# Start-up reordering: first-pair lead-in ahead of the A-table spread, table preparation moved to GpSimd, constant loads split

A Trainium2 kernel in raw Bass, reviewed for correctness before it was run.

## The reference

~~~python
import numpy as np
import jax
import jax.numpy as jnp
def _softmax(x, axis=-1):
    return jax.nn.softmax(x, axis=axis)
def _gelu(x):
    return jax.nn.gelu(x, approximate=True)
def _silu(x):
    return jax.nn.silu(x)
def _sigmoid(x):
    return jax.nn.sigmoid(x)
def _layernorm(x, axis=-1, eps=1e-05):
    m = jnp.mean(x, axis=axis, keepdims=True)
    v = jnp.var(x, axis=axis, keepdims=True)
    return (x - m) / jnp.sqrt(v + eps)
def _scatter_add(tgt, idx, src, axis=0):
    return tgt.at[idx].add(src)
def _segment_sum(src, seg, n):
    return jax.ops.segment_sum(src, seg, n)
kernel_name = 'mk_cond_resid_d2_seqx_r4_0ffcd6'
def setup_inputs(seed: int=0):
    np.random.seed(seed)
    _w = jnp.asarray
    def _rec_inputs():
        import jax
        import jax.numpy as jnp
        _rk = jax.random.key(seed)
        x = -0.000125 + 0.9999 * jax.random.normal(jax.random.fold_in(_rk, 1), (128, 64, 1024), jnp.float32)
        _lenS = 64 - jax.random.randint(jax.random.fold_in(_rk, 7), (128,), 0, max(1, 64 // 4) + 1, jnp.int32)
        _lenS2 = 64 - jax.random.randint(jax.random.fold_in(_rk, 8), (128,), 0, max(1, 64 // 4) + 1, jnp.int32)
        itok_B_3_7 = jax.random.randint(jax.random.fold_in(_rk, 11), (128,), 3, 8, jnp.int32)
        itok_B_0_15 = jax.random.randint(jax.random.fold_in(_rk, 12), (128,), 0, 16, jnp.int32)
        return (x, itok_B_3_7, itok_B_0_15)
    x, itok_B_3_7, itok_B_0_15 = _rec_inputs()
    def _L0_cond_setup():
        import jax, jax.numpy as jnp
        import numpy as np
        RANK = 16
        ALPHA = 16.0
        SCALING = ALPHA / RANK
        N_ADAPTERS = 8
        IN_F = 1024
        OUT_F = 1024
        BATCH = 4
        SEQ = 512
        key = jax.random.key(seed)
        kx, ka, kb, ki = jax.random.split(key, 4)
        x = jax.random.normal(kx, (BATCH, SEQ, IN_F), dtype=jnp.float32)
        A = jax.random.normal(ka, (N_ADAPTERS, OUT_F, RANK), dtype=jnp.float32) * 0.02
        B = jax.random.normal(kb, (N_ADAPTERS, RANK, IN_F), dtype=jnp.float32) * 0.02
        adapter_ids = jax.random.randint(ki, (BATCH,), 0, N_ADAPTERS, dtype=jnp.int32)
        return {'x': x, 'A': A, 'B': B, 'adapter_ids': adapter_ids}
    _L0_cond_all = _L0_cond_setup()
    _L0_cond_in = {k: v for k, v in _L0_cond_all.items() if k in ('A', 'B')}
    del _L0_cond_all
    def _L1_cond_setup():
        import jax, jax.numpy as jnp
        import numpy as np
        NUM_CONDITIONS = 16
        IN_CH = 64
        OUT_CH = 64
        B = 64
        T = 1024
        key = jax.random.key(seed)
        k_x, k_w, k_c = jax.random.split(key, 3)
        x = jax.random.normal(k_x, (B, IN_CH, T), dtype=jnp.float32)
        bound = float(np.sqrt(6.0 / IN_CH))
        weights = jax.random.uniform(k_w, (NUM_CONDITIONS, IN_CH, OUT_CH), dtype=jnp.float32, minval=-bound, maxval=bound)
        condition = jax.random.randint(k_c, (B,), 0, NUM_CONDITIONS, dtype=jnp.int64)
        return {'x': x, 'weights': weights, 'condition': condition}
    _L1_cond_all = _L1_cond_setup()
    _L1_cond_in = {k: v for k, v in _L1_cond_all.items() if k in ('weights',)}
    del _L1_cond_all
    return {'x': x, 'itok_B_3_7': itok_B_3_7, 'itok_B_0_15': itok_B_0_15, 'L0_cond_A': _L0_cond_in['A'], 'L0_cond_B': _L0_cond_in['B'], 'L1_cond_weights': _L1_cond_in['weights']}
def reference(x, itok_B_3_7, itok_B_0_15, L0_cond_A, L0_cond_B, L1_cond_weights):
    import jax
    import jax.numpy as jnp
    def _L0_cond_ref(x, A, B, adapter_ids):
        import jax, jax.numpy as jnp
        import numpy as np
        RANK = 16
        ALPHA = 16.0
        SCALING = ALPHA / RANK
        N_ADAPTERS = 8
        IN_F = 1024
        OUT_F = 1024
        BATCH = 4
        SEQ = 512
        B_sel = B[adapter_ids]
        A_sel = A[adapter_ids]
        Bx = jnp.einsum('bni,bri->bnr', x, B_sel)
        out = jnp.einsum('bnr,bor->bno', Bx, A_sel)
        return out * SCALING
    def _L1_cond_ref(x, weights, condition):
        import jax, jax.numpy as jnp
        import numpy as np
        NUM_CONDITIONS = 16
        IN_CH = 64
        OUT_CH = 64
        B = 64
        T = 1024
        W = weights[condition]
        return jnp.einsum('bct,bcd->bdt', x, W)
    x = x + _L0_cond_ref(x, L0_cond_A, L0_cond_B, itok_B_3_7)
    x = x + _L1_cond_ref(x, L1_cond_weights, itok_B_0_15)
    return x
_drawn_inputs = setup_inputs
def setup_inputs(seed=0):
    import zlib
    import numpy as np
    out = dict(_drawn_inputs(seed))
    spreads = {}
    factors = {}
    for name, (base, spread) in spreads.items():
        noise = np.random.default_rng([zlib.crc32(name.encode()), seed]).standard_normal(out[name].shape)
        drawn = base * np.exp(spread * noise) if base else spread * noise
        out[name] = jnp.asarray(drawn.astype(out[name].dtype))
    for name, factor in factors.items():
        out[name] = (out[name] * factor).astype(out[name].dtype)
    return out
~~~

## The kernel before

This version passed the check below.

~~~python
from contextlib import ExitStack
import concourse.bass as bass
from concourse import mybir
ALU = mybir.AluOpType
F32 = mybir.dt.float32
F32R = mybir.dt.float32r
I32 = mybir.dt.int32
P = 128
PAIR = 2
RING = 4
BANK = 512
SLOTS = 4
TILE_COLS = 32
def cond_resid_kernel(nc, x, adapter_id, mix_id, lora_a, lora_b, mix_w, ident, pair_mask, spread, low_rows, slot_part,
                      chunk_rows, out):
    batches, C, T = x.shape
    adapters, _, R = lora_a.shape
    mixes = mix_w.shape[0]
    pairs = batches // PAIR
    K = T // P
    H = T // BANK
    KH = K // H
    AH = adapters // H
    PART = P // PAIR
    assert C == PART and adapters * R == P and PAIR * SLOTS * R == P and PAIR * R == TILE_COLS
    assert pairs % RING == 0 and H == 2
    x_dram = x.rearrange("(n b) c t -> n (b c) t", b=PAIR)
    out_dram = out.rearrange("(n b) c t -> n (b c) t", b=PAIR)
    with ExitStack() as ctx:
        def sb(name, shape, dt=F32):
            return ctx.enter_context(nc.sbuf_tensor(name, shape, dt))
        def psum(name, shape):
            return ctx.enter_context(nc.psum_tensor(name, shape, F32))
        def sem(name):
            return ctx.enter_context(nc.semaphore(name))
        ids_ahead = (1, 2, 2)
        ids_top = (adapters, adapters, mixes)
        ids_raw = sb("ids_raw", [1, 2, batches], I32)
        ids = sb("ids", [1, 3, batches + 4], I32)
        identity = sb("identity", [P, P])
        pair_diag = sb("pair_diag", [P, P])
        spread_sb = sb("spread_sb", [P, P])
        low_sb = sb("low_sb", [P, 1])
        slot_sb = sb("slot_sb", [P, 2, P])
        chunk_sb = sb("chunk_sb", [P, K])
        pick_chunk = sb("pick_chunk", [P, K, 2, P], F32R)
        a_turned = sb("a_turned", [P, 2, T], F32R)
        a_rows = sb("a_rows", [P, adapters, K, R])
        b_rows = sb("b_rows", [P, T])
        b_table = sb("b_table", [P, K, adapters, R])
        a_table = sb("a_table", [P, adapters, T], F32R)
        w_full = sb("w_full", [P, mixes, C])
        x_sb = sb("x_sb", [P, RING, T])
        x_hi = sb("x_hi", [P, RING, T], F32R)
        x_lo = sb("x_lo", [P, RING, T], F32R)
        x_t = sb("x_t", [P, 2, K, P])
        b_pair = sb("b_pair", [P, 2, K, PAIR, R])
        w_pair = sb("w_pair", [P, 2, P])
        w_pair_parts = sb("w_pair_parts", [P, 2, 2, P], F32R)
        a_pair = sb("a_pair", [P, 2, T], F32R)
        bx_t = sb("bx_t", [P, P])
        bx = sb("bx", [P, P])
        v_hi = sb("v_hi", [P, P], F32R)
        v_pair = sb("v_pair", [P, 2, P], F32R)
        y_sb = sb("y_sb", [P, RING, T])
        ps_xt = psum("ps_xt", [P, 2, BANK])
        ps_out = psum("ps_out", [P, 2, H, BANK])
        ps_bx = psum("ps_bx", [P, BANK])
        ps_sv = psum("ps_sv", [P, 2, P])
        ps_s, ps_v = ps_sv[:, 0, :], ps_sv[:, 1, :]
        consts_loaded = sem("consts_loaded")
        ids_loaded = sem("ids_loaded")
        identity_loaded = sem("identity_loaded")
        ids_ready = sem("ids_ready")
        a_loaded = sem("a_loaded")
        b_loaded = sem("b_loaded")
        w_loaded = sem("w_loaded")
        zeroed = sem("zeroed")
        bt_turned = sem("bt_turned")
        bt_copied = sem("bt_copied")
        chunks_ready = sem("chunks_ready")
        at_turned = sem("at_turned")
        at_high = sem("at_high")
        at_low = sem("at_low")
        at_spread = sem("at_spread")
        at_copied = [sem("at_copied_act"), sem("at_copied_dve")]
        w_table = sem("w_table")
        x_loaded = [sem(f"x_loaded{s}") for s in range(RING)]
        xt_turned = sem("xt_turned")
        xt_copied = sem("xt_copied")
        bx_summed = sem("bx_summed")
        bx_masked = sem("bx_masked")
        bx_spread = sem("bx_spread")
        bx_copied = sem("bx_copied")
        v_made = sem("v_made")
        v_high = sem("v_high")
        v_split = sem("v_split")
        x_high = sem("x_high")
        x_low = sem("x_low")
        b_picked = sem("b_picked")
        w_picked = sem("w_picked")
        w_high = sem("w_high")
        w_split = sem("w_split")
        a_picked = sem("a_picked")
        w_used = sem("w_used")
        out_summed = sem("out_summed")
        y_copied = sem("y_copied")
        y_stored = [sem(f"y_stored{s}") for s in range(RING)]
        block = ctx.enter_context(nc.Block())
        def spread_bank(g):
            return ps_out[:, g // H % 2, g % H, :]
        def a_table_part(g):
            k, h = g // H, g % H
            return a_table[:, h * AH:(h + 1) * AH, :].rearrange("p n (o k) -> p k n o", k=K)[:, k, :, :]
        def past(eng, semaphore, count):
            if not isinstance(count, int) or count > 0:
                eng.wait_ge(semaphore, count)
        def turns(eng, step, ahead, first=1):
            def steps(turn, s):
                ids_of = {}
                def picked(user, t):
                    if user not in ids_of:
                        ids_of[user] = turn_ids(eng, user, turn, s)
                    return ids_of[user][t]
                for t in range(s, RING):
                    step(turn, t, picked)
            steps(-1, RING - ahead)
            for turn in range(first):
                steps(turn, 0)
            with eng.Fori(first, pairs // RING - 1) as turn:
                steps(turn, 0)
            steps(pairs // RING - 1, 0)
        def exists(turn, s):
            return not isinstance(turn, int) or 0 <= turn * RING + s < pairs
        def id_column(user):
            return ids_ahead[user] % 2 * PAIR
        def turn_ids(eng, user, turn, s):
            first = turn * RING + s + ids_ahead[user]
            steps = range(s, RING)
            if isinstance(turn, int):
                steps = [t for t in steps if exists(turn, t + ids_ahead[user])]
                first = turn * RING + min(steps, default=0) + ids_ahead[user]
            if not steps:
                return {}
            at = first * PAIR + id_column(user)
            _, values = nc.values_load_multi_w_load_instructions(
                ids[0:1, user, bass.ds(at, PAIR * len(steps))], engines=[eng.engine], min_val=0,
                max_val=ids_top[user] - 1, skip_runtime_bounds_check_because="the ids were clamped to the table")
            return {t: values[PAIR * i:PAIR * (i + 1)] for i, t in enumerate(steps)}
        @block.sync
        def _(sp):
            sp.dma_start(identity[:], ident).then_inc(identity_loaded, 16)
            sp.dma_start(a_rows[:].rearrange("p n k r -> p n (k r)"),
                         lora_a.rearrange("n (p k) r -> p n (k r)", k=K)).then_inc(a_loaded, 16)
            sp.dma_start(b_rows[:], lora_b.rearrange("n r i -> (n r) i")).then_inc(b_loaded, 16)
            def load(turn, s):
                if not exists(turn, s):
                    return
                n = turn * RING + s
                past(sp, xt_turned, H * (n - RING + 1))
                past(sp, x_low, n - RING + 1)
                sp.dma_start(x_sb[:, s % RING, :], x_dram[n]).then_inc(x_loaded[s % RING], 16)
            def store(turn, s):
                if not exists(turn, s):
                    return
                n = turn * RING + s
                past(sp, y_copied, H * (n + 1))
                sp.dma_start(out_dram[n], y_sb[:, s % RING, :]).then_inc(y_stored[s % RING], 16)
            def step(turn, s, _):
                load(turn, s + 3)
                store(turn, s - 1)
            turns(sp, step, 3)
            store(pairs // RING - 1, RING - 1)
            for s in range(RING):
                sp.wait_ge(y_stored[s], 16 * pairs // RING)
        @block.gpsimd
        def _(pool):
            def step(turn, s, _):
                n = turn * RING + s + 2
                if exists(turn, s + 2):
                    past(pool, x_high, n + 1)
                    past(pool, w_used, n - RING + 1)
                    q = (s + 2) % RING
                    nc.gpsimd.tensor_tensor(x_lo[:, q, :], x_sb[:, q, :], x_hi[:, q, :].bitcast(F32),
                                            ALU.subtract).then_inc(x_low, 1)
            turns(pool, step, 2)
        @block.scalar
        def _(act):
            for kind, source in enumerate((adapter_id, mix_id)):
                act.dma_start(ids_raw[0:1, kind, :], source.rearrange("(a b) -> a b", a=1)).then_inc(ids_loaded, 16)
            for dst, src in ((slot_sb, slot_part), (chunk_sb, chunk_rows), (pair_diag, pair_mask),
                             (spread_sb, spread), (low_sb, low_rows)):
                act.dma_start(dst[:], src).then_inc(consts_loaded, 16)
            for b in range(PAIR):
                act.dma_start(w_full[b * PART:(b + 1) * PART],
                              mix_w.rearrange("m c d -> c m d")).then_inc(w_loaded, 16)
            for h in range(H):
                act.wait_ge(at_turned, h + 1)
                nc.scalar.copy(a_turned[:, 0, h * BANK:(h + 1) * BANK], ps_out[:, 0, h, :]).then_inc(at_high, 1)
            for h in range(H):
                act.wait_ge(bt_turned, h + 1)
                nc.scalar.copy(b_table[:, h * KH:(h + 1) * KH].rearrange("p k n r -> p k (n r)"),
                               ps_xt[:, h, :].rearrange("p (k n) -> p k n", k=KH)).then_inc(bt_copied, 1)
            for g in range(0, H * K, 2):
                act.wait_ge(at_spread, g + 1)
                nc.scalar.copy(a_table_part(g), spread_bank(g)).then_inc(at_copied[0], 1)
            act.wait_ge(ids_ready, 3)
            act.wait_ge(w_table, PAIR)
            act.wait_ge(zeroed, 1)
            def pick_w(turn, s, picked):
                if not exists(turn, s):
                    return
                n = turn * RING + s
                chosen = picked(2, s - ids_ahead[2])
                past(act, v_made, n - 1)
                past(act, w_split, n - 1)
                for b in range(PAIR):
                    half = slice(b * PART, (b + 1) * PART)
                    last = nc.scalar.copy(w_pair[half, s % 2, half].rearrange("p (m d) -> p m d", m=1),
                                          w_full[half, bass.ds(chosen[b], 1), :])
                last.then_inc(w_picked, 1)
            def pick_b(turn, s, picked):
                if not exists(turn, s):
                    return
                n = turn * RING + s
                chosen = picked(1, s - ids_ahead[1])
                past(act, bx_summed, n - 1)
                for b in range(PAIR):
                    last = nc.scalar.copy(b_pair[:, s % 2, :, b, :].rearrange("p k (n r) -> p k n r", n=1),
                                          b_table[:, :, bass.ds(chosen[b], 1), :])
                last.then_inc(b_picked, 1)
            def copy_xt(turn, s, h):
                if not exists(turn, s):
                    return
                n = turn * RING + s
                past(act, xt_turned, H * n + h + 1)
                past(act, bx_summed, n - 1)
                nc.scalar.copy(x_t[:, s % 2, h * KH:(h + 1) * KH, :],
                               ps_xt[:, h, :].rearrange("p (k c) -> p k c", k=KH)).then_inc(xt_copied, 1)
            def copy_y(turn, s, h):
                if not exists(turn, s):
                    return
                n = turn * RING + s
                past(act, out_summed, H * n + h + 1)
                past(act, y_stored[s % RING], 16 * (turn + s // RING))
                nc.scalar.copy(y_sb[:, s % RING, h * BANK:(h + 1) * BANK],
                               ps_out[:, s % 2, h, :]).then_inc(y_copied, 1)
            def step(turn, s, picked):
                n = turn * RING + s
                copy_y(turn, s - 1, 0)
                if exists(turn, s):
                    past(act, bx_spread, n + 1)
                    past(act, v_made, n)
                    nc.scalar.copy(bx[:], ps_s).then_inc(bx_copied, 1)
                copy_xt(turn, s + 1, 0)
                copy_y(turn, s - 1, 1)
                if exists(turn, s):
                    past(act, v_made, n + 1)
                    past(act, v_split, n)
                    nc.scalar.copy(v_hi[:], ps_v).then_inc(v_high, 1)
                copy_xt(turn, s + 1, 1)
                pick_b(turn, s + 2, picked)
                pick_w(turn, s + 2, picked)
            turns(act, step, 2, first=2)
            for h in range(H):
                copy_y(pairs // RING - 1, RING - 1, h)
        @block.vector
        def _(dve):
            nc.vector.memset(w_pair[:], 0.0).then_inc(zeroed, 1)
            dve.wait_ge(consts_loaded, 5 * 16)
            for k in range(K):
                nc.vector.tensor_scalar(pick_chunk[:, k, :, :], slot_sb[:], chunk_sb[:, k:k + 1], None,
                                        ALU.mult).then_inc(chunks_ready, 1)
            for h in range(H):
                dve.wait_ge(at_high, h + 1)
                nc.vector.tensor_tensor(a_turned[:, 1, h * BANK:(h + 1) * BANK], ps_out[:, 0, h, :],
                                        a_turned[:, 0, h * BANK:(h + 1) * BANK].bitcast(F32),
                                        ALU.subtract).then_inc(at_low, 1)
            dve.wait_ge(ids_loaded, 2 * 16)
            for user in range(3):
                nc.vector.tensor_scalar(ids[0:1, user, id_column(user):id_column(user) + batches],
                                        ids_raw[0:1, user // 2, :], 0, ids_top[user] - 1,
                                        ALU.max, ALU.min).then_inc(ids_ready, 1)
            dve.wait_ge(identity_loaded, 16)
            dve.wait_ge(w_loaded, PAIR * 16)
            for b in range(PAIR):
                half = slice(b * PART, (b + 1) * PART)
                eye = identity[half, half].rearrange("p (m c) -> p m c", m=1).to_broadcast([PART, mixes, C])
                nc.vector.tensor_tensor(w_full[half], w_full[half], eye, ALU.add).then_inc(w_table, 1)
            for g in range(1, H * K, 2):
                dve.wait_ge(at_spread, g + 1)
                nc.vector.tensor_copy(a_table_part(g), spread_bank(g)).then_inc(at_copied[1], 1)
            dve.wait_ge(ids_ready, 3)
            for half in at_copied:
                dve.wait_ge(half, H * K // 2)
            def high_x(turn, s):
                if not exists(turn, s):
                    return
                n = turn * RING + s
                past(dve, x_loaded[s % RING], 16 * (turn + s // RING + 1))
                past(dve, w_used, n - RING + 1)
                nc.vector.tensor_copy(x_hi[:, s % RING, :], x_sb[:, s % RING, :]).then_inc(x_high, 1)
            def split_w(turn, s):
                if not exists(turn, s):
                    return
                n = turn * RING + s
                past(dve, w_picked, n + 1)
                past(dve, w_used, n - 1)
                hi, lo = w_pair_parts[:, s % 2, 0, :], w_pair_parts[:, s % 2, 1, :]
                nc.vector.tensor_copy(hi, w_pair[:, s % 2, :]).then_inc(w_high, 1)
                past(dve, w_high, n + 1)
                nc.vector.tensor_tensor(lo, w_pair[:, s % 2, :], hi.bitcast(F32), ALU.subtract).then_inc(w_split, 1)
            def pick_a(turn, s, picked):
                if not exists(turn, s):
                    return
                n = turn * RING + s
                chosen = picked(0, s - ids_ahead[0])
                past(dve, out_summed, H * (n - 1))
                for b in range(PAIR):
                    half = slice(b * PART, (b + 1) * PART)
                    last = nc.vector.tensor_copy(
                        a_pair[half, s % 2, :].rearrange("p (n t) -> p n t", n=1),
                        a_table[half, bass.ds(chosen[b], 1), :])
                last.then_inc(a_picked, 1)
            def split_v(turn, s):
                if not exists(turn, s):
                    return
                n = turn * RING + s
                past(dve, v_high, n + 1)
                past(dve, out_summed, H * (n - 1))
                nc.vector.scalar_tensor_tensor(out=v_pair[:, s % 2, :], in0=v_hi[:].bitcast(F32),
                                               scalar=low_sb[:, 0:1], in1=ps_v,
                                               op0=ALU.mult, op1=ALU.add).then_inc(v_split, 1)
            def mask_bx(turn, s):
                if not exists(turn, s):
                    return
                n = turn * RING + s
                past(dve, bx_summed, n + 1)
                past(dve, bx_spread, n)
                nc.vector.tensor_tensor(bx_t[:], ps_bx[:, 0:P], pair_diag[:], ALU.mult).then_inc(bx_masked, 1)
            def step(turn, s, picked):
                high_x(turn, s + 2)
                pick_a(turn, s + 1, picked)
                split_w(turn, s + 1)
                split_v(turn, s)
                mask_bx(turn, s + 1)
            turns(dve, step, 2)
        @block.tensor
        def _(pe):
            pe.wait_ge(identity_loaded, 16)
            pe.wait_ge(a_loaded, 16)
            for h in range(H):
                for n in range(AH):
                    last = nc.tensor.transpose(ps_out[:, 0, h, n * P:(n + 1) * P],
                                               a_rows[:, h * AH + n, :, :].rearrange("p k r -> p (k r)"),
                                               identity[:])
                last.then_inc(at_turned, 1)
            pe.wait_ge(b_loaded, 16)
            for h in range(H):
                for k in range(KH):
                    last = nc.tensor.transpose(ps_xt[:, h, k * P:(k + 1) * P],
                                               b_rows[:, (h * KH + k) * P:(h * KH + k + 1) * P], identity[:])
                last.then_inc(bt_turned, 1)
            pe.wait_ge(chunks_ready, K)
            pe.wait_ge(at_low, H)
            for g in range(H * K):
                k, h = g // H, g % H
                past(pe, at_copied[g % 2], g // 2 - 1)
                for part in range(2):
                    last = nc.tensor.matmul(spread_bank(g), pick_chunk[:, k, part, :],
                                            a_turned[:, part, h * BANK:(h + 1) * BANK],
                                            start=(part == 0), stop=(part == 1))
                last.then_inc(at_spread, 1)
            for half in at_copied:
                pe.wait_ge(half, H * K // 2)
            pe.wait_ge(bt_copied, H)
            def turn_x(turn, s, h):
                if not exists(turn, s):
                    return
                n = turn * RING + s
                if h == 0:
                    past(pe, x_loaded[s % RING], 16 * (turn + s // RING + 1))
                past(pe, xt_copied, H * (n - 1) + h + 1)
                for k in range(KH):
                    at = (h * KH + k) * P
                    last = nc.tensor.transpose(ps_xt[:, h, k * P:(k + 1) * P],
                                               x_sb[:, s % RING, at:at + P], identity[:])
                last.then_inc(xt_turned, 1)
            def sum_bx(turn, s, h):
                if not exists(turn, s):
                    return
                n = turn * RING + s
                if h == 0:
                    past(pe, b_picked, n + 1)
                    past(pe, bx_masked, n)
                past(pe, xt_copied, H * n + h + 1)
                for k in range(h * KH, (h + 1) * KH):
                    g = k % 4
                    last = nc.tensor.matmul(ps_bx[g * TILE_COLS:(g + 1) * TILE_COLS, 0:P],
                                            b_pair[:, s % 2, k, :, :].rearrange("p b r -> p (b r)"),
                                            x_t[:, s % 2, k, :], start=(h == 0), stop=(h == H - 1),
                                            tile_position=(0, g * TILE_COLS))
                if h == H - 1:
                    last.then_inc(bx_summed, 1)
            def spread_bx(turn, s):
                if not exists(turn, s):
                    return
                n = turn * RING + s
                past(pe, bx_masked, n + 1)
                past(pe, bx_copied, n)
                past(pe, v_split, n)
                nc.tensor.matmul(ps_s, bx_t[:], spread_sb[:], start=True, stop=True).then_inc(bx_spread, 1)
            def make_v(turn, s):
                if not exists(turn, s):
                    return
                n = turn * RING + s
                past(pe, bx_copied, n + 1)
                past(pe, w_picked, n + 1)
                nc.tensor.matmul(ps_v, bx[:], w_pair[:, s % 2, :], start=True, stop=True).then_inc(v_made, 1)
            def mix(turn, s, h):
                if not exists(turn, s):
                    return
                n = turn * RING + s
                if h == 0:
                    past(pe, w_split, n + 1)
                    past(pe, x_low, n + 1)
                past(pe, y_copied, H * (n - 2) + h + 1)
                cols = slice(h * BANK, (h + 1) * BANK)
                q = s % RING
                hi, lo = w_pair_parts[:, s % 2, 0, :], w_pair_parts[:, s % 2, 1, :]
                nc.tensor.matmul(ps_out[:, s % 2, h, :], hi, x_hi[:, q, cols], start=True, stop=False)
                nc.tensor.matmul(ps_out[:, s % 2, h, :], hi, x_lo[:, q, cols], start=False, stop=False)
                last = nc.tensor.matmul(ps_out[:, s % 2, h, :], lo, x_hi[:, q, cols], start=False, stop=False)
                if h == H - 1:
                    last.then_inc(w_used, 1)
            def add_adapter(turn, s, h):
                if not exists(turn, s):
                    return
                n = turn * RING + s
                if h == 0:
                    past(pe, v_split, n + 1)
                    past(pe, a_picked, n + 1)
                nc.tensor.matmul(ps_out[:, s % 2, h, :], v_pair[:, s % 2, :],
                                 a_pair[:, s % 2, h * BANK:(h + 1) * BANK],
                                 start=False, stop=True).then_inc(out_summed, 1)
            def step(turn, s, _):
                turn_x(turn, s + 1, 0)
                spread_bx(turn, s)
                mix(turn, s, 0)
                make_v(turn, s)
                turn_x(turn, s + 1, 1)
                mix(turn, s, 1)
                sum_bx(turn, s + 1, 0)
                sum_bx(turn, s + 1, 1)
                add_adapter(turn, s, 0)
                add_adapter(turn, s, 1)
            turns(pe, step, 1)
_INS = ["x", "itok_B_3_7", "itok_B_0_15", "L0_cond_A", "L0_cond_B", "L1_cond_weights"]
def kernel(**inputs):
    import numpy as _np
    import concourse.bacc as _bacc
    from concourse import mybir as _mybir
    from concourse.bass_utils import run_bass_kernel_spmd as _run
    named = {name: _np.ascontiguousarray(inputs[name]) for name in _INS}
    rank = named["L0_cond_A"].shape[2]
    row = _np.arange(P)
    batch_of_tile_row = row % TILE_COLS // rank
    batch_of_row = row // (P // PAIR)
    slot = row // rank % SLOTS
    named["ident"] = _np.eye(P, dtype=_np.float32)
    named["pair_mask"] = (batch_of_tile_row[:, None] == batch_of_row[None, :]).astype(_np.float32)
    named["spread"] = ((batch_of_tile_row[:, None] == batch_of_row[None, :])
                       & (row[:, None] % rank == row[None, :] % rank)).astype(_np.float32)
    named["low_rows"] = -(slot // 2)[:, None].astype(_np.float32)
    same_rank = row[:, None] % rank == row[None, :] % rank
    named["slot_part"] = _np.stack([same_rank & (slot[None, :] % 2 == part) for part in range(2)], 1).astype(_np.float32)
    named["chunk_rows"] = _np.repeat(_np.eye(P // rank, dtype=_np.float32), rank, axis=0)
    nc = _bacc.Bacc("TRN2", target_bir_lowering=False, num_devices=1)
    arrays, args = {}, []
    for name, a in named.items():
        arrays[f"in_{name}_dram"] = a
        args.append(nc.dram_tensor(f"in_{name}_dram", a.shape, _mybir.dt.from_np(a.dtype), kind="ExternalInput").ap())
    shape = named["x"].shape
    args.append(nc.dram_tensor("out_0_dram", shape, _mybir.dt.float32, kind="ExternalOutput").ap())
    cond_resid_kernel(nc, *args)
    r = _run(nc, [arrays], core_ids=[0])
    return r.results[0]["out_0_dram"]
~~~

## The change

The change shortens the kernel's start-up. The first pair's transposes, its rank-space product and its id-driven picks on ACT (`pick_b`, `pick_w`) run before the A-table is spread, so that work no longer queues behind the sixteen spread groups. Zeroing `w_pair` and adding the identity to `w_full` move from the Vector engine to GpSimd, the `w_full` loads move to the Sync queue, and the two constants needed first get a semaphore of their own. A small Scalar copy runs early so that the activation table is loaded before it is needed.

~~~diff
--- before.py
+++ after.py
@@ -35,8 +35,9 @@
             return ctx.enter_context(nc.semaphore(name))
         ids_ahead = (1, 2, 2)
         ids_top = (adapters, adapters, mixes)
         ids_raw = sb("ids_raw", [1, 2, batches], I32)
+        unread = sb("unread", [1, 1])
         ids = sb("ids", [1, 3, batches + 4], I32)
         identity = sb("identity", [P, P])
         pair_diag = sb("pair_diag", [P, P])
         spread_sb = sb("spread_sb", [P, P])
@@ -70,8 +71,9 @@
         ps_s, ps_v = ps_sv[:, 0, :], ps_sv[:, 1, :]
         consts_loaded = sem("consts_loaded")
         ids_loaded = sem("ids_loaded")
         identity_loaded = sem("identity_loaded")
+        slots_loaded = sem("slots_loaded")
         ids_ready = sem("ids_ready")
         a_loaded = sem("a_loaded")
         b_loaded = sem("b_loaded")
         w_loaded = sem("w_loaded")
@@ -114,23 +116,24 @@
             return a_table[:, h * AH:(h + 1) * AH, :].rearrange("p n (o k) -> p k n o", k=K)[:, k, :, :]
         def past(eng, semaphore, count):
             if not isinstance(count, int) or count > 0:
                 eng.wait_ge(semaphore, count)
-        def turns(eng, step, ahead, first=1):
-            def steps(turn, s):
-                ids_of = {}
-                def picked(user, t):
-                    if user not in ids_of:
-                        ids_of[user] = turn_ids(eng, user, turn, s)
-                    return ids_of[user][t]
-                for t in range(s, RING):
-                    step(turn, t, picked)
-            steps(-1, RING - ahead)
+        def turn_steps(eng, step, turn, s):
+            ids_of = {}
+            def picked(user, t):
+                if user not in ids_of:
+                    ids_of[user] = turn_ids(eng, user, turn, s)
+                return ids_of[user][t]
+            for t in range(s, RING):
+                step(turn, t, picked)
+        def lead_in(eng, step, ahead):
+            turn_steps(eng, step, -1, RING - ahead)
+        def turns(eng, step, first=1):
             for turn in range(first):
-                steps(turn, 0)
+                turn_steps(eng, step, turn, 0)
             with eng.Fori(first, pairs // RING - 1) as turn:
-                steps(turn, 0)
-            steps(pairs // RING - 1, 0)
+                turn_steps(eng, step, turn, 0)
+            turn_steps(eng, step, pairs // RING - 1, 0)
         def exists(turn, s):
             return not isinstance(turn, int) or 0 <= turn * RING + s < pairs
         def id_column(user):
             return ids_ahead[user] % 2 * PAIR
@@ -152,8 +155,11 @@
             sp.dma_start(identity[:], ident).then_inc(identity_loaded, 16)
             sp.dma_start(a_rows[:].rearrange("p n k r -> p n (k r)"),
                          lora_a.rearrange("n (p k) r -> p n (k r)", k=K)).then_inc(a_loaded, 16)
             sp.dma_start(b_rows[:], lora_b.rearrange("n r i -> (n r) i")).then_inc(b_loaded, 16)
+            for b in range(PAIR):
+                sp.dma_start(w_full[b * PART:(b + 1) * PART],
+                             mix_w.rearrange("m c d -> c m d")).then_inc(w_loaded, 16)
             def load(turn, s):
                 if not exists(turn, s):
                     return
                 n = turn * RING + s
@@ -168,45 +174,55 @@
                 sp.dma_start(out_dram[n], y_sb[:, s % RING, :]).then_inc(y_stored[s % RING], 16)
             def step(turn, s, _):
                 load(turn, s + 3)
                 store(turn, s - 1)
-            turns(sp, step, 3)
+            lead_in(sp, step, 3)
+            turns(sp, step)
             store(pairs // RING - 1, RING - 1)
             for s in range(RING):
                 sp.wait_ge(y_stored[s], 16 * pairs // RING)
         @block.gpsimd
         def _(pool):
+            nc.gpsimd.memset(w_pair[:], 0.0).then_inc(zeroed, 1)
+            pool.wait_ge(zeroed, 1)
+            pool.wait_ge(identity_loaded, 16)
+            pool.wait_ge(w_loaded, PAIR * 16)
+            for b in range(PAIR):
+                half = slice(b * PART, (b + 1) * PART)
+                eye = identity[half, half].rearrange("p (m c) -> p m c", m=1).to_broadcast([PART, mixes, C])
+                past(pool, w_table, b)
+                nc.gpsimd.tensor_tensor(w_full[half], w_full[half], eye, ALU.add).then_inc(w_table, 1)
             def step(turn, s, _):
                 n = turn * RING + s + 2
                 if exists(turn, s + 2):
                     past(pool, x_high, n + 1)
                     past(pool, w_used, n - RING + 1)
                     q = (s + 2) % RING
                     nc.gpsimd.tensor_tensor(x_lo[:, q, :], x_sb[:, q, :], x_hi[:, q, :].bitcast(F32),
                                             ALU.subtract).then_inc(x_low, 1)
-            turns(pool, step, 2)
+            pool.wait_ge(w_table, PAIR)
+            lead_in(pool, step, 2)
+            turns(pool, step)
         @block.scalar
         def _(act):
+            for dst, src in ((slot_sb, slot_part), (chunk_sb, chunk_rows)):
+                act.dma_start(dst[:], src).then_inc(slots_loaded, 16)
             for kind, source in enumerate((adapter_id, mix_id)):
                 act.dma_start(ids_raw[0:1, kind, :], source.rearrange("(a b) -> a b", a=1)).then_inc(ids_loaded, 16)
-            for dst, src in ((slot_sb, slot_part), (chunk_sb, chunk_rows), (pair_diag, pair_mask),
-                             (spread_sb, spread), (low_sb, low_rows)):
+            for dst, src in ((pair_diag, pair_mask), (spread_sb, spread), (low_sb, low_rows)):
                 act.dma_start(dst[:], src).then_inc(consts_loaded, 16)
-            for b in range(PAIR):
-                act.dma_start(w_full[b * PART:(b + 1) * PART],
-                              mix_w.rearrange("m c d -> c m d")).then_inc(w_loaded, 16)
+            act.wait_ge(identity_loaded, 16)
+            nc.scalar.copy(unread[:], identity[0:1, 0:1])
             for h in range(H):
                 act.wait_ge(at_turned, h + 1)
                 nc.scalar.copy(a_turned[:, 0, h * BANK:(h + 1) * BANK], ps_out[:, 0, h, :]).then_inc(at_high, 1)
             for h in range(H):
                 act.wait_ge(bt_turned, h + 1)
                 nc.scalar.copy(b_table[:, h * KH:(h + 1) * KH].rearrange("p k n r -> p k (n r)"),
                                ps_xt[:, h, :].rearrange("p (k n) -> p k n", k=KH)).then_inc(bt_copied, 1)
-            for g in range(0, H * K, 2):
-                act.wait_ge(at_spread, g + 1)
-                nc.scalar.copy(a_table_part(g), spread_bank(g)).then_inc(at_copied[0], 1)
             act.wait_ge(ids_ready, 3)
             act.wait_ge(w_table, PAIR)
+            act.wait_ge(bt_copied, H)
             act.wait_ge(zeroed, 1)
             def pick_w(turn, s, picked):
                 if not exists(turn, s):
                     return
@@ -260,15 +276,18 @@
                     nc.scalar.copy(v_hi[:], ps_v).then_inc(v_high, 1)
                 copy_xt(turn, s + 1, 1)
                 pick_b(turn, s + 2, picked)
                 pick_w(turn, s + 2, picked)
-            turns(act, step, 2, first=2)
+            lead_in(act, step, 2)
+            for g in range(0, H * K, 2):
+                act.wait_ge(at_spread, g + 1)
+                nc.scalar.copy(a_table_part(g), spread_bank(g)).then_inc(at_copied[0], 1)
+            turns(act, step, first=2)
             for h in range(H):
                 copy_y(pairs // RING - 1, RING - 1, h)
         @block.vector
         def _(dve):
-            nc.vector.memset(w_pair[:], 0.0).then_inc(zeroed, 1)
-            dve.wait_ge(consts_loaded, 5 * 16)
+            dve.wait_ge(slots_loaded, 2 * 16)
             for k in range(K):
                 nc.vector.tensor_scalar(pick_chunk[:, k, :, :], slot_sb[:], chunk_sb[:, k:k + 1], None,
                                         ALU.mult).then_inc(chunks_ready, 1)
             for h in range(H):
@@ -280,20 +299,8 @@
             for user in range(3):
                 nc.vector.tensor_scalar(ids[0:1, user, id_column(user):id_column(user) + batches],
                                         ids_raw[0:1, user // 2, :], 0, ids_top[user] - 1,
                                         ALU.max, ALU.min).then_inc(ids_ready, 1)
-            dve.wait_ge(identity_loaded, 16)
-            dve.wait_ge(w_loaded, PAIR * 16)
-            for b in range(PAIR):
-                half = slice(b * PART, (b + 1) * PART)
-                eye = identity[half, half].rearrange("p (m c) -> p m c", m=1).to_broadcast([PART, mixes, C])
-                nc.vector.tensor_tensor(w_full[half], w_full[half], eye, ALU.add).then_inc(w_table, 1)
-            for g in range(1, H * K, 2):
-                dve.wait_ge(at_spread, g + 1)
-                nc.vector.tensor_copy(a_table_part(g), spread_bank(g)).then_inc(at_copied[1], 1)
-            dve.wait_ge(ids_ready, 3)
-            for half in at_copied:
-                dve.wait_ge(half, H * K // 2)
             def high_x(turn, s):
                 if not exists(turn, s):
                     return
                 n = turn * RING + s
@@ -313,8 +320,10 @@
             def pick_a(turn, s, picked):
                 if not exists(turn, s):
                     return
                 n = turn * RING + s
+                if isinstance(turn, int) and n == 0:
+                    dve.wait_ge(ids_ready, 3)
                 chosen = picked(0, s - ids_ahead[0])
                 past(dve, out_summed, H * (n - 1))
                 for b in range(PAIR):
                     half = slice(b * PART, (b + 1) * PART)
@@ -334,18 +343,29 @@
             def mask_bx(turn, s):
                 if not exists(turn, s):
                     return
                 n = turn * RING + s
+                if isinstance(turn, int) and n == 0:
+                    dve.wait_ge(consts_loaded, 3 * 16)
                 past(dve, bx_summed, n + 1)
                 past(dve, bx_spread, n)
                 nc.vector.tensor_tensor(bx_t[:], ps_bx[:, 0:P], pair_diag[:], ALU.mult).then_inc(bx_masked, 1)
             def step(turn, s, picked):
-                high_x(turn, s + 2)
+                if not isinstance(turn, int) or turn >= 0:
+                    high_x(turn, s + 2)
                 pick_a(turn, s + 1, picked)
                 split_w(turn, s + 1)
                 split_v(turn, s)
                 mask_bx(turn, s + 1)
-            turns(dve, step, 2)
+            for s in range(2):
+                high_x(0, s)
+            for g in range(1, H * K, 2):
+                dve.wait_ge(at_spread, g + 1)
+                nc.vector.tensor_copy(a_table_part(g), spread_bank(g)).then_inc(at_copied[1], 1)
+            for half in at_copied:
+                dve.wait_ge(half, H * K // 2)
+            lead_in(dve, step, 1)
+            turns(dve, step)
         @block.tensor
         def _(pe):
             pe.wait_ge(identity_loaded, 16)
             pe.wait_ge(a_loaded, 16)
@@ -360,20 +380,8 @@
                 for k in range(KH):
                     last = nc.tensor.transpose(ps_xt[:, h, k * P:(k + 1) * P],
                                                b_rows[:, (h * KH + k) * P:(h * KH + k + 1) * P], identity[:])
                 last.then_inc(bt_turned, 1)
-            pe.wait_ge(chunks_ready, K)
-            pe.wait_ge(at_low, H)
-            for g in range(H * K):
-                k, h = g // H, g % H
-                past(pe, at_copied[g % 2], g // 2 - 1)
-                for part in range(2):
-                    last = nc.tensor.matmul(spread_bank(g), pick_chunk[:, k, part, :],
-                                            a_turned[:, part, h * BANK:(h + 1) * BANK],
-                                            start=(part == 0), stop=(part == 1))
-                last.then_inc(at_spread, 1)
-            for half in at_copied:
-                pe.wait_ge(half, H * K // 2)
             pe.wait_ge(bt_copied, H)
             def turn_x(turn, s, h):
                 if not exists(turn, s):
                     return
@@ -453,9 +461,22 @@
                 sum_bx(turn, s + 1, 0)
                 sum_bx(turn, s + 1, 1)
                 add_adapter(turn, s, 0)
                 add_adapter(turn, s, 1)
-            turns(pe, step, 1)
+            lead_in(pe, step, 1)
+            pe.wait_ge(chunks_ready, K)
+            pe.wait_ge(at_low, H)
+            for g in range(H * K):
+                k, h = g // H, g % H
+                past(pe, at_copied[g % 2], g // 2 - 1)
+                for part in range(2):
+                    last = nc.tensor.matmul(spread_bank(g), pick_chunk[:, k, part, :],
+                                            a_turned[:, part, h * BANK:(h + 1) * BANK],
+                                            start=(part == 0), stop=(part == 1))
+                last.then_inc(at_spread, 1)
+            for half in at_copied:
+                pe.wait_ge(half, H * K // 2)
+            turns(pe, step)
 _INS = ["x", "itok_B_3_7", "itok_B_0_15", "L0_cond_A", "L0_cond_B", "L1_cond_weights"]
 def kernel(**inputs):
     import numpy as _np
     import concourse.bacc as _bacc
~~~

## The check

The check is the build for the chip, then a run in the instruction-level simulator with its race detector on. The run must end, and the outputs must be finite and agree with the reference within bounds. The ways it can end:

A. it passes
B. a data race: two accesses to the same memory (SBUF, PSUM or DRAM) that nothing orders, a PSUM bank conflict among them
C. a semaphore race: a wait that different increments can meet, or an increment or clear that is not ordered with a wait and can change what the wait sees
D. deadlock or hang: instructions wait on each other for ever, whether the build finds the cycle, the simulator stops, or the run times out
E. NaN or inf turns up in an output or on the way
F. wrong values: finite, but they differ from the reference by more than the check allows
G. a read of memory that was never written or still holds another tile's data, or an access out of bounds
H. the build refuses the kernel: no space, an operand or instruction that the hardware rules do not allow, or a check of the builder such as low-precision accumulation
I. the chip stops the program with an error

## The review, before the run

Numbers used: 64 pairs, K=8, H=2, RING=4, and 16 spread groups with 8 per copying engine.

**Deadlock in the new order.** This is the riskiest area.
- PE does the A and B transposes, then `pe.wait_ge(bt_copied, H)`, then `lead_in(pe, step, 1)`. That lead-in is turn -1, s=3, so it runs `turn_x` and `sum_bx` for n=0.
- It needs `x_loaded[0]`≥16, `b_picked`≥1 and `xt_copied`≥1 and 2. SP's first three loads wait for nothing.
- ACT reaches `pick_b` for n=0 in its own lead-in at s=2, and `copy_xt` for n=0 at s=3. Before that it waits for `ids_ready` 3, `w_table` 2, `bt_copied` 2 and `zeroed` 1.
- DVE increments `ids_ready` before its first `at_spread` wait. Pool's `w_table` depends only on DMAs and Pool's own increments.
- After its lead-in ACT takes the even groups. DVE takes the odd ones after `high_x(0, 0)` and `high_x(0, 1)`, which wait only for loads.
- PE's `past(pe, at_copied[g % 2], g // 2 - 1)` first blocks at g=4, when both copiers can proceed. No cycle was found.

**ps_xt and ps_bx.** The lead-in rewrites `ps_xt` after `bt_copied` reaches 2, so the B copies are finished. `ps_bx` has no earlier user, and `mask_bx` for n=0 waits for `bx_summed`≥1.

**ps_out.** The spread still waits for `at_low` H. That covers DVE's reads and, through `at_high`, ACT's. PE waits for 8 on both `at_copied` semaphores before `turns(pe, step)`, so `mix` for n=0 cannot overwrite an unread spread bank.

**a_table.** Both writers are covered by DVE's two `at_copied` waits ahead of `lead_in(dve, step, 1)`, where `pick_a` for n=0 runs.

**b_table.** ACT now reads its own copies with no spread work in between. The added `act.wait_ge(bt_copied, H)` orders that read after the write.

**w_pair.** Pool's memset increments `zeroed`, and ACT waits for it before `pick_w`. DVE and PE read after `w_picked`, so the zeroed off-diagonal blocks reach them by the same chain.

**w_full.** Both SP loads (32 in total) precede the adds, and ACT waits for `w_table` 2. The two halves are disjoint. The wait before b=1 can only be met by the b=0 increment.

**Constants.** `slots_loaded` has two DMAs and is waited for at 32. `consts_loaded` now has three and is waited for at 48. That second wait sits in `mask_bx` at n=0, which precedes the first `split_v` (`low_sb`). PE reads `spread_sb` only after `bx_masked`, which follows that wait.

**ids.** `pick_a` at turn -1, s=4 gives n=0, so `dve.wait_ge(ids_ready, 3)` is emitted before `picked` loads registers. DVE's lead-in now starts at s=3. `turn_ids` keeps only t=3 and gives first=0, the same address as before.

**high_x count.** n=0 and n=1 are issued by hand, the lead-in skips the call, and turn 0 begins at n=2. `x_high` still equals n+1, which is what Pool waits for.

**x_sb reuse.** The load for n=4 waits for `xt_turned`≥2 and `x_low`≥1. These cover PE, Pool and, through `x_high`, DVE. Both waits for `x_loaded[0]`≥16 are past before it can climb to 32.

**Steady state.** Fori bodies, trip ranges and per-step order are unchanged. Python conditions on n are guarded by `isinstance(turn, int)`.

**Build rules.** GpSimd touches only SBUF. Its add has both inputs on the same start partition (0 or 64), with a zero-step broadcast that was legal on DVE. `unread` is four bytes, and `identity_loaded` is waited for before it is written; nobody reads it. SBUF use stays near 160 KiB per partition, PSUM stays at eight banks, and one semaphore is added.

**Numerics.** The same fp32 add runs on another engine, and the matmul operands are the same.

**Least trust.** The place that deserves the least is the interleaving of ACT's lead-in with PE's, since each waits for the other inside it. The order `turn_x`, `copy_xt`, `sum_bx` resolves with `b_picked` already issued.

Chances: A 88%, B 4%, C 2%, D 2%, E 0.5%, F 1%, G 0.5%, H 1.5%, I 0.5%.

Forecast: A

## The result

The version passed the check.

## An earlier try

An earlier version of this change failed with a data race:

~~~text
RaceCondition: Serialization hazard (Pool instruction with Q7 core 4 writing SBUF partitions 64-79 then Pool instruction with Q7 core 0 writing SBUF partitions 64-79): the earlier instruction is Pool instruction #5 and engine Pool is only synchronized with Pool instructions through #4 when the current instruction issues; two Q7 cores both reading, or both writing, the same 16 SBUF partitions at the same time can corrupt data and hang the Pool engine (seen on trn2 hardware). Make the Pool engine wait for the earlier instruction's completion before it issues the current one.
Earlier instruction:
I-178 :  PL Memset out=[dt.float32@w_pair_set:[[256, 128], [1, 256]]] mode=Const constant=0  update:S[zeroed]++1
Current instruction:
I-182 :  PL TensorTensor out=[dt.float32@w_full_set+65536:[[1024, 64], [1, 1024]]] in=[dt.float32@w_full_set+65536:[[1024, 64], [1, 1024]], dt.float32@identity_set+8256:[[128, 64], [0, 16], [1, 64]]] op=AluOpType.add  update:S[w_table]++1
~~~

From that version to this one:

~~~diff
--- before.py
+++ after.py
@@ -183,11 +183,13 @@
         @block.gpsimd
         def _(pool):
             nc.gpsimd.memset(w_pair[:], 0.0).then_inc(zeroed, 1)
+            pool.wait_ge(zeroed, 1)
             pool.wait_ge(identity_loaded, 16)
             pool.wait_ge(w_loaded, PAIR * 16)
             for b in range(PAIR):
                 half = slice(b * PART, (b + 1) * PART)
                 eye = identity[half, half].rearrange("p (m c) -> p m c", m=1).to_broadcast([PART, mixes, C])
+                past(pool, w_table, b)
                 nc.gpsimd.tensor_tensor(w_full[half], w_full[half], eye, ALU.add).then_inc(w_table, 1)
             def step(turn, s, _):
                 n = turn * RING + s + 2
@@ -197,6 +199,7 @@
                     q = (s + 2) % RING
                     nc.gpsimd.tensor_tensor(x_lo[:, q, :], x_sb[:, q, :], x_hi[:, q, :].bitcast(F32),
                                             ALU.subtract).then_inc(x_low, 1)
+            pool.wait_ge(w_table, PAIR)
             lead_in(pool, step, 2)
             turns(pool, step)
         @block.scalar
@@ -218,6 +221,7 @@
                                ps_xt[:, h, :].rearrange("p (k n) -> p k n", k=KH)).then_inc(bt_copied, 1)
             act.wait_ge(ids_ready, 3)
             act.wait_ge(w_table, PAIR)
+            act.wait_ge(bt_copied, H)
             act.wait_ge(zeroed, 1)
             def pick_w(turn, s, picked):
                 if not exists(turn, s):
~~~

## Which parts matter

Each of these was run through the same check:

- the change without its part at lines 178 to 209 (from `def step(turn, s, _):`) of the kernel before: failed with a data race ("RaceCondition: Single-core race (core 0) / WRITE(w_full) without proper synchronization with prior op WRITE(w_full) that updates w_loaded to 16, but this WRITE only waited on w_loaded >= 0. Both are SDMA packets (numbered per (queue, engine) ring, over the whole run, in the order their producers registered them): prior is packets on HWDGE queue of SP (qSPDynamicHW) engines 0,1,2,3,4,5,6,7,8,9,10,11,12,13,14,15 (#3 on engine 0); current is packets on HWDGE queue of Activation (qActDynamicHW) engines 0,1,2,3,4,5,6,7,8,9,10,11,12,13,14,15 (#7 on engine 0): ")
- the change without its part at lines 347 to 457 (from `turns(dve, step, 2)`) of the kernel before: failed with a data race ("RaceCondition: Single-core race (core 0) / READ(ids) without proper synchronization with prior op WRITE(ids) which is DVE instruction #11, but this READ is only synchronized with DVE instructions through #0. / Prior Instruction I-1303 : DVE TensorScalarPtr wait:S[ids_loaded]>=32 out=[dt.int32@ids_set+2:[[396, 1], [1, 128]]] in=[dt.int32@ids_raw_set:[[256, 1], [1, 128]], 0, 7] op0=AluOpType.max reverse0=False op1=AluOpType.min reverse1=False apply_transpose=False is_tensor_scalar_addr=False is_scalar_tensor_tensor=False is_tensor_tensor_scan=False negate_")

## Why

**Pool start-up.** This is the place the runs decide. The earlier try had the same memset and the same adds but no wait on Pool's own increments between them, and it failed. The report pairs the memset of `w_pair` with the add whose output is `w_full_set+65536`. With a row of 1024 elements that offset is partition 64, so it is the b=1 add.

The two instructions share no bytes. The clash is over partitions: the report has core 4 writing partitions 64-79 for the 128-partition memset, and core 0 writing the same partitions for an add that starts at 64. For b=0 the reported pattern would put core 0 on partitions 0-15 in both instructions, which fits the report falling on b=1.

In the passing version `pool.wait_ge(zeroed, 1)` stands between memset and adds, and closes the reported pair. The mirror case follows. After the b=1 add, Pool's first `x_lo` subtract covers 128 partitions, so 64-79 should go back to core 4. `x_high` comes from DVE and says nothing about the add, so `pool.wait_ge(w_table, PAIR)` is what orders that pair.

`past(pool, w_table, b)` emits nothing for b=0 and waits for 1 at b=1. By the quoted rule the two adds touch different partitions, so the rule does not show that wait to be needed. The added lines went in together; none was left out singly (not run).

**b_table.** Before the change, ACT's reads in `pick_b` came after its spread copies. Those waited for `at_spread`, and PE in turn waited for ACT's earlier `at_copied` increments. That chain also proved the `b_table` copies complete. With the spread moved behind ACT's lead-in the chain is gone, and `act.wait_ge(bt_copied, H)` replaces it. Dropping only that line is not run.

**w_full loads.** The loads moved from ACT's queue to SP's. The run without the part at lines 178 to 209 failed with two writes of `w_full`, one from each queue. The new SP loads and the removal of the ACT loads are two ends of one move.

**ids.** The wait `dve.wait_ge(ids_ready, 3)` now sits in `pick_a` behind `n == 0`. `pick_a` reaches n=0 only at turn -1, s=3, where the call `pick_a(turn, s + 1, picked)` gives it s=4. In the run without the part at lines 347 to 457, DVE calls `turns(dve, step, 2)`. The new `turns` has no lead-in and takes the 2 as `first`.

Its first `pick_a` is then n=1, so the guarded wait is never emitted. The report names DVE instruction #11: eight `pick_chunk` products, two `at_low` subtracts, then the clamp for user 0. The `consts_loaded` wait in `mask_bx` hangs on the same guard; no run isolates it.

**PE and ACT inside the lead-in.** PE issues both halves of `turn_x` for n=0 before `sum_bx`. Its `xt_copied` counts there are at most 0, so it waits for no copy there. ACT increments `b_picked` for n=0 in its step s=2, then takes `copy_xt` at s=3 against `xt_turned` 1 and 2. PE's `sum_bx` then finds `b_picked` at 1 or more and `xt_copied` at 1 and 2. Moving `sum_bx` for h=1 ahead of `turn_x` for h=1 would make PE wait for a copy whose input it had not yet made (not run).

**ps_out and a_table.** The spread waits for `at_low` H, so DVE and ACT have finished with the turned A. PE waits for both `at_copied` counts of 8 before `turns(pe, step)`, and DVE before `lead_in(dve, step, 1)`. No run removes these waits alone: the run without the part at lines 347 to 457 also lacks DVE's `at_copied` waits, but it stopped at `ids`.

The evidence does not settle which of the added Pool waits is strictly needed, nor whether start-up became shorter.

## On a chip

A pass in the simulator leaves open whether start-up is shorter on a chip, including whether the early copy into `unread` hides the activation-table load that the Trainium skill's page "ScalarE: Activation LUTs" prices at about 2.7 µs; no timing is shown. For the Pool ordering, the tool message itself says that the unsynchronised form can corrupt data and hang the Pool engine, as seen on trn2 hardware, and the waits in the code close the reported pair.

## The review in hindsight

The forecast was right. It was decided by following the lead-in of PE, ACT and DVE with counts, and by tying each wait to the first n that emits it. The `n == 0` guard on `ids_ready` and the `bt_copied` wait were both traced correctly, and the run without DVE's lead-in bears the first one out.

One gap lies in the `w_full` paragraph. "The two halves are disjoint. The wait before b=1 can only be met by the b=0 increment." is true as it stands, but treats the hazard as one of bytes and counts. It never asks which Q7 core serves which partitions when a 128-partition memset is followed by an add starting at partition 64. That was the fault of the earlier try.

`pool.wait_ge(zeroed, 1)` and `pool.wait_ge(w_table, PAIR)`, Pool waiting on its own increments, were the visible sign of it, and the review gave neither a reason. It placed least trust in the PE and ACT lead-in instead, which held.

## What to carry to other kernels

When work moves to GpSimd, compare the partition ranges of Pool instructions that no completion wait separates, as well as their bytes. In the report above, a 128-partition instruction and one starting at partition 64 put different cores on the same partitions, and the report asks for a wait on the earlier instruction's completion. The Trainium skill's page "GPSIMD Engine Reference" likewise says that consecutive Pool instructions are no barrier between cores. When a loop's lead-in is moved or split, check that every wait guarded by a first-trip condition is still emitted, and that both ends of a moved load are changed.
